# A change to a kernel

A Trainium2 kernel in Tile for eight cores. Each change is traced through the code before it is run; then its result is given, and at the end why.

## The inputs

From the reference program:

~~~python
kernel_name = 'mk_hybrid_d1_jaxref_r4_00306e'
~~~

The reference program's inputs, by name, type and shape, before any split over the cores:

~~~text
L0_attn_a_x: bfloat16 [1, 4096, 256]
L0_attn_a_Wq: bfloat16 [256, 256]
L0_attn_a_Wk: bfloat16 [256, 256]
L0_attn_a_Wv: bfloat16 [256, 256]
L0_attn_a_Wo: bfloat16 [256, 256]
L0_attn_a_bo: bfloat16 [256]
L0_attn_a_denom_bias: bfloat16 [1, 16, 1, 1]
L0_attn_b_q_proj_weight: bfloat16 [256, 256]
L0_attn_b_k_proj_weight: bfloat16 [256, 256]
L0_attn_b_v_proj_weight: bfloat16 [256, 256]
L0_attn_b_o_proj_weight: bfloat16 [256, 256]
L0_ffn_phi_w: bfloat16 [2048, 256]
L0_ffn_phi_b: bfloat16 [2048]
L0_ffn_expert_w: bfloat16 [64, 256, 256]
L0_ffn_expert_b: bfloat16 [64, 256]
~~~

## The kernel

This version passes the check below.

~~~python
from contextlib import ExitStack
import concourse.bass as bass
from concourse import mybir
BF = mybir.dt.bfloat16
F32 = mybir.dt.float32
ACTF = mybir.ActivationFunctionType
ALU = mybir.AluOpType
AX = mybir.AxisListType
ET = mybir.EngineType
G8 = [list(range(8))]
FULL = {"A": 1.08, "B": 1.25}
def input_shard_spec():
    m = ("core_a", "core_b", "hbm")
    return {
        "L0_attn_a_denom_bias": (None, m, None, None),
        "L0_ffn_expert_w": (m, None, None),
        "L0_ffn_expert_b": (m, None),
    }
def kernel(tc, ins, outs):
    nc = tc.nc
    V, S, G, PE, SP = nc.vector, nc.scalar, nc.gpsimd, nc.tensor, nc.sync
    out = outs[0]
    PSUM = bass.MemoryType.PSUM
    st = ExitStack()
    const = st.enter_context(tc.tile_pool(name="const", bufs=1))
    work = st.enter_context(tc.tile_pool(name="work", bufs=2))
    psO = st.enter_context(tc.tile_pool(name="psO", bufs=1, space=PSUM))
    pools = {}
    def banks(name, bufs, side=False):
        if "pool" in pools:
            pools.pop("stack").close()
        pools["stack"] = ExitStack()
        pools["side"] = side
        pools["pool"] = pools["stack"].enter_context(tc.tile_pool(name=name, bufs=bufs, space=PSUM))
    turns = [0]
    def mt(shape, dtype, name):
        turns[0] ^= 1
        if turns[0] and pools.get("side"):
            return pools["pool"].tile(shape, dtype, name=name, tag="side")
        return psO.tile(shape, dtype, name=name, tag="misc")
    def bank(shape, dtype=F32):
        return pools["pool"].tile(shape, dtype, name="bank")
    def warm(n, after=None):
        ps = psO.tile([128, 512], F32, name="ops")
        if after is not None:
            PE.matmul(ps[:, 0:128], lhsT=after, rhs=after, start=True, stop=True, skip_group_check=True)
        for _ in range(n):
            PE.matmul(ps[:], lhsT=nomask[:, 0:128], rhs=nomask[:], start=True, stop=True, skip_group_check=True)
    def exchange(dst, src, repeat=None, rearrange=None):
        with tc.collective(replica_groups=G8, shared_outs=[dst], sems=1) as cc:
            (recv,) = cc.sems
            inc = cc.remote_dma_broadcast_einops(
                dst, src, remote_sem=recv, repeat=repeat, rearrange=rearrange
            )
            cc.wait_inc(recv, inc, acquire=[dst])
    pid = SP.partition_id()
    x_sb = [const.tile([128, 256], F32, name="x_sb%d" % t) for t in range(4)]
    x_ld = [const.tile([128, 256], BF, name="x_ld%d" % t) for t in range(4)]
    xv = ins["L0_attn_a_x"][0].rearrange("(t r p) d -> t r p d", r=8, p=128)
    for t in range(4):
        SP.dma_start(out=x_ld[t][:], in_=xv[t, bass.ds(pid, 1)].rearrange("o p d -> (o p) d"))
    wn = {}
    wns = const.tile([128, 8, 2, 256], BF, name="wns", tag="wn")
    for key, nm, eng in (
        ("qA", "L0_attn_a_Wq", S), ("kA", "L0_attn_a_Wk", S), ("vA", "L0_attn_a_Wv", S),
        ("oA", "L0_attn_a_Wo", SP),
        ("qB", "L0_attn_b_q_proj_weight", None), ("kB", "L0_attn_b_k_proj_weight", None),
        ("vB", "L0_attn_b_v_proj_weight", None), ("oB", "L0_attn_b_o_proj_weight", None),
    ):
        t_ = wns[:, len(wn)]
        wn[key] = t_
        if eng is not None:
            eng.dma_start(out=t_, in_=ins[nm][:, :].rearrange("(o p) i -> p o i", p=128))
    phn = const.tile([128, 16, 256], BF, name="phn", tag="XTX")
    phb = const.tile([128, 2048], BF, name="phb")
    G.memset(phb[:], 0.0)
    ew = const.tile([128, 8, 2, 256], BF, name="ew")
    eb = const.tile([128, 2, 256], BF, name="eb")
    def late_loads():
        G.memset(phn[0:1, 0, 0:1], 0.0)
        SP.dma_start(out=phn[:], in_=ins["L0_ffn_phi_w"][:, :].rearrange("(o p) i -> p o i", p=128))
        SP.dma_start(out=phb[0:1, :], in_=ins["L0_ffn_phi_b"][:].partition_broadcast(1))
        yield 2
        for key, nm in (("qB", "L0_attn_b_q_proj_weight"), ("kB", "L0_attn_b_k_proj_weight"),
                        ("vB", "L0_attn_b_v_proj_weight"), ("oB", "L0_attn_b_o_proj_weight")):
            G.memset(wn[key][0:1, 0, 0:1], 0.0)
            SP.dma_start(out=wn[key], in_=ins[nm][:, :].rearrange("(o p) i -> p o i", p=128))
        G.memset(ew[0:1, 0, 0, 0:1], 0.0)
        SP.dma_start(out=ew[:], in_=ins["L0_ffn_expert_w"][:, :, :].rearrange("n (k p) h -> p n k h", p=128))
        G.memset(eb[:], 0.0)
        for n in range(8):
            SP.dma_start(out=eb[32 * (n % 4):32 * (n % 4) + 32, n // 4, :],
                         in_=ins["L0_ffn_expert_b"][n].partition_broadcast(32))
        for t in range(4):
            yield 1
            add_bias(t)
    def add_bias(t):
        G.tensor_tensor(out=x_sb[t][:], in0=x_ld[t][:], in1=bo[:], op=ALU.add)
    bo = const.tile([128, 256], BF, name="bo")
    SP.dma_start(out=bo[:], in_=ins["L0_attn_a_bo"][:].partition_broadcast(128))
    db_ld = const.tile([128, 2], BF, name="db_ld")
    SP.dma_start(out=db_ld[:], in_=ins["L0_attn_a_denom_bias"][0, :, 0, 0].partition_broadcast(128))
    edb = const.tile([128, 2], F32, name="edb")
    def diag_fill(ap, pattern, base):
        G.affine_select(out=ap, in_=ap, pattern=pattern, compare_op=ALU.not_equal, fill=1.0,
                        base=base, channel_multiplier=1)
    ident = const.tile([128, 128], BF, name="ident")
    V.memset(ident[:], 0.0)
    diag_fill(ident[:], [[-1, 128]], 0)
    ones = const.tile([128, 128], BF, name="ones")
    V.memset(ones[:], 1.0)
    mhalf = const.tile([128, 4], F32, name="mhalf")
    V.memset(mhalf[:], -0.5)
    tri = const.tile([128, 4, 128], BF, name="tri")
    V.memset(tri[:], 0.0)
    G.affine_select(out=tri[:], in_=tri[:], pattern=[[0, 4], [1, 128]], compare_op=ALU.is_ge, fill=-1e30,
                    base=0, channel_multiplier=-1)
    nomask = const.tile([128, 512], BF, name="nomask")
    V.memset(nomask[:], 0.0)
    QA = [const.tile([128, 8, 128], BF, name="QA%d" % t) for t in range(2)] * 2
    KA = [const.tile([128, 8, 128], BF, name="KA%d" % t) for t in range(2)] * 2
    VA = [const.tile([128, 8, 2, 32], BF, name="VA%d" % t) for t in range(4)]
    U32 = mybir.dt.uint32
    for t in range(4):
        if t < 2:
            V.memset(QA[t][:].bitcast(U32), 0)
            V.memset(KA[t][:].bitcast(U32), 0)
            for u in range(4):
                V.memset(KA[t][:, :, 32 * u + 16:32 * u + 18], 1.0)
        V.memset(VA[t][:].bitcast(U32), 0)
        G.memset(VA[t][:, :, :, 16:17], 1.0)
    fold = const.tile([128, 64], BF, name="fold")
    G.memset(fold[:], 0.0)
    diag_fill(fold[:], [[-1, 64]], 0)
    diag_fill(fold[:], [[-1, 64]], -64)
    QT = [const.tile([128, 8, 128], BF, name="QT%d" % t) for t in range(4)]
    KT = [const.tile([128, 8, 128], BF, name="KT%d" % t) for t in range(4)]
    S.activation(out=edb[:], in_=db_ld[:], func=ACTF.Exp)
    WT = {a: const.tile([128, 2, 8, 3, 32], BF, name="WT" + a) for a in "AB"}
    WoT = {a: const.tile([32, 8, 256], BF, name="WoT" + a) for a in "AB"}
    phT = const.tile([128, 2, 2048], BF, name="phT")
    def prep_qkv(a):
        for qi, q in enumerate("qkv"):
            w = wn[q + a]
            ps = bank([128, 2, 256], BF) if a == "A" else mt([128, 2, 256], BF, name="wps")
            for i in range(2):
                for o in range(2):
                    PE.transpose(ps[:, i, o * 128:(o + 1) * 128], w[:, o, i * 128:(i + 1) * 128], ident[:])
            src = ps[:].rearrange("p i (s c) -> p i s c", c=32)
            if a == "A":
                S.copy(out=WT[a][:, :, :, qi, :], in_=src)
            else:
                V.tensor_copy(out=WT[a][:, :, :, qi, :], in_=src)
            yield 1
    def prep_o(a):
        w = wn["o" + a]
        for rr in range(2):
            ps = mt([32, 4, 256], BF, name="wps2")
            for r in range(4):
                for o in range(2):
                    PE.transpose(ps[:, r, o * 128:(o + 1) * 128],
                                 w[:, o, (rr * 4 + r) * 32:(rr * 4 + r) * 32 + 32], ident[:])
            V.tensor_copy(out=WoT[a][:, rr * 4:rr * 4 + 4, :], in_=ps[:])
            yield 1
    def prep_phi():
        for i in range(2):
            for h in range(2):
                ps = mt([128, 1024], BF, name="wps3")
                for o in range(8):
                    PE.transpose(ps[:, o * 128:(o + 1) * 128], phn[:, h * 8 + o, i * 128:(i + 1) * 128], ident[:])
                V.tensor_copy(out=phT[:, i, h * 1024:(h + 1) * 1024], in_=ps[:])
                yield 1
    def ln_stats(xin):
        stats = work.tile([128, 6], F32, name="stats")
        mv = work.tile([128, 2], F32, name="mv")
        rstd = work.tile([128, 1], F32, name="rstd")
        V.bn_stats(out=stats[:], in_=xin)
        V.bn_aggr(out=mv[:], in_=stats[:])
        V.tensor_scalar(out=rstd[:], in0=mv[:, 1:2], scalar1=1e-5, scalar2=None, op0=ALU.add)
        G.tensor_tensor(out=rstd[:], in0=rstd[:], in1=mhalf[:, 0:1], op=ALU.pow)
        return mv, rstd
    def ln_norm(t, xin, st_):
        mv, rstd = st_
        xn = work.tile([128, 256], BF, name="xn%d" % t, bufs=1)
        V.tensor_scalar(out=xn[:], in0=xin, scalar1=mv[:, 0:1], scalar2=rstd[:],
                        op0=ALU.subtract, op1=ALU.mult)
        return xn
    def ln_turn(t, xn, ps, eng=None):
        for i in range(2):
            PE.transpose(ps[:, i], xn[:, i * 128:(i + 1) * 128], ident[:])
        xT = work.tile([128, 2, 128], BF, name="xT%d" % t, bufs=1)
        if eng is S:
            S.copy(out=xT[:], in_=ps[:])
        else:
            V.tensor_copy(out=xT[:], in_=ps[:])
        return xT
    RXt = [const.tile([128, 8, 96], BF, name="RX%d" % t) for t in range(2)]
    RX23 = const.tile([128, 8, 2, 96], BF, name="RX23")
    RX = [RXt[0][:], RXt[1][:], RX23[:, :, 0], RX23[:, :, 1]]
    def front_sum(a, t):
        if a == "A":
            return None
        return bank([128, 256])
    def front_stats(a, t, ps):
        xin = x_ld[t][:]
        if a == "B":
            V.tensor_tensor(out=x_sb[t][:], in0=x_sb[t][:], in1=ps[:], op=ALU.add)
            xin = x_sb[t][:]
        return xin, ln_stats(xin)
    def front_norm(a, t, ps):
        return ln_norm(t, *front_stats(a, t, ps))
    def qkv(a, xT, hf, ps, TXt, eng):
        for i in range(2):
            PE.matmul(ps[:], lhsT=xT[:, i], rhs=WT[a][:, i, 4 * hf:4 * hf + 4].rearrange("p s q c -> p (s q c)"),
                      start=(i == 0), stop=(i == 1))
        dst = TXt[:, 4 * hf:4 * hf + 4, :]
        if eng is S:
            S.copy(out=dst, in_=ps[:].rearrange("p (s c) -> p s c", c=96))
        else:
            V.tensor_copy(out=dst, in_=ps[:].rearrange("p (s c) -> p s c", c=96))
    def front_rest(a, xs, TX):
        for i in range(2):
            if i and a == "B":
                for lo in range(0, 16, 8):
                    ps = mt([128, 256], F32, name="cps")
                    combine_mm(3, ps[:], lo, lo + 8, True)
                    V.tensor_tensor(out=x_sb[3][:], in0=x_sb[3][:], in1=ps[:], op=ALU.add)
                    yield 1
                xs[1] = ln_norm(3, x_sb[3][:], ln_stats(x_sb[3][:]))
                yield 2
            xT = ln_turn(2 + i, xs[i], mt([128, 2, 128], BF, name="xtp"))
            yield 1
            for hf in range(2):
                qkv(a, xT, hf, mt([128, 384], F32, name="qkvps"), TX[:, :, i], V)
                yield 1
        exchange(RX23[:].rearrange("p r t f -> p r (t f)"), TX[:].rearrange("p r t f -> p r (t f)"),
                 rearrange="R p S f -> S p R f")
        yield 4
    def turn(src, dst, t):
        ps = mt([128, 8, 128], BF, name="btp")
        for u in range(8):
            PE.transpose(ps[:, u], src[t][:, u], ident[:])
        V.tensor_copy(out=dst[t][:], in_=ps[:])
    def row_max(t, QAv):
        neg = work.tile([128, 128], F32, name="neg", tag="xt", bufs=1)
        V.memset(neg[:], 0.0)
        G.affine_select(out=neg[:], in_=neg[:], pattern=[[-1, 128]], compare_op=ALU.is_ge, fill=-1e30,
                        base=0, channel_multiplier=1)
        for T in range(8):
            for h in range(2):
                rows = slice(32 * h, 32 * h + 16)
                nk = 8 * t + T + 1
                mxs = work.tile([128, 9], F32, name="mxs")
                n = 0
                for k0 in range(0, nk, 4):
                    w = min(4, nk - k0)
                    ps = mt([128, 512], F32, name="rmp")
                    PE.matmul(ps[:, 0:w * 128], lhsT=QT[t][rows, T],
                              rhs=KT[k0 // 8][rows, k0 % 8:k0 % 8 + w].rearrange("p t c -> p (t c)"),
                              start=True, stop=True)
                    if k0 + w == nk:
                        d = slice((w - 1) * 128, w * 128)
                        V.tensor_tensor(out=ps[:, d], in0=ps[:, d], in1=neg[:], op=ALU.add)
                    V.tensor_reduce(out=mxs[:, n:n + 1], in_=ps[:, 0:w * 128], axis=AX.X, op=ALU.max)
                    n += 1
                m = work.tile([128, 1], F32, name="mrow")
                hi = work.tile([128, 2], BF, name="mhi")
                V.tensor_reduce(out=m[:], in_=mxs[:, 0:n], axis=AX.X, op=ALU.max)
                V.tensor_scalar(out=hi[:, 0:1], in0=m[:], scalar1=-1.0, scalar2=None, op0=ALU.mult)
                V.scalar_tensor_tensor(out=hi[:, 1:2], in0=m[:], scalar=-1.0, in1=hi[:, 0:1],
                                       op0=ALU.mult, op1=ALU.subtract)
                for u in range(2):
                    V.tensor_copy(out=QAv[:, T, u, h, 16:18], in_=hi[:])
    def build(a, t):
        QAv = QA[t][:].rearrange("p T (u h c) -> p T u h c", u=2, h=2)
        KAv = KA[t][:].rearrange("p T (u h c) -> p T u h c", u=2, h=2)
        Rq = RX[t][:, :, 0:32].rearrange("p T (h c) -> p T h c", c=16)
        Rk = RX[t][:, :, 32:64].rearrange("p T (h c) -> p T h c", c=16)
        Rv = RX[t][:, :, 64:96].rearrange("p T (h c) -> p T h c", c=16)
        while pending(("build", t - 1)) or t > 1 and pending("front"):
            yield 1
        for u in range(2):
            (V if t == 0 else G).tensor_copy(out=KAv[:, :, u, :, 0:16], in_=Rk)
        for u in range(2):
            if t == 0:
                S.copy(out=QAv[:, :, u, :, 0:16], in_=Rq)
            else:
                G.tensor_copy(out=QAv[:, :, u, :, 0:16], in_=Rq)
        G.tensor_copy(out=VA[t][:, :, :, 0:16], in_=Rv)
        if a == "B" and not slow:
            own = work.tile([128, 8, 2, 16], F32, name="own", tag="thb", bufs=1)
            V.tensor_tensor(out=own[:], in0=Rq, in1=Rk, op=ALU.mult)
            owns = work.tile([128, 8, 2], F32, name="owns", bufs=1)
            V.tensor_reduce(out=owns[:], in_=own[:], axis=AX.X, op=ALU.add)
            for u in range(2):
                V.tensor_scalar(out=QAv[:, :, u, :, 16], in0=owns[:], scalar1=-1.0, scalar2=-240.0,
                                op0=ALU.mult, op1=ALU.add)
        yield 2
        if t == 0:
            for src, dst, eng in ((KA, KT, V), (QA, QT, S)):
                ps = bank([128, 8, 128], BF)
                for u in range(8):
                    PE.transpose(ps[:, u], src[t][:, u], ident[:])
                if eng is S:
                    S.copy(out=dst[t][:], in_=ps[:])
                else:
                    V.tensor_copy(out=dst[t][:], in_=ps[:])
        else:
            turn(KA, KT, t)
            yield 1
            turn(QA, QT, t)
        if slow:
            row_max(t, QAv)
            turn(QA, QT, t)
        yield 1
    OS = {}
    CHK = const.tile([128, 960], F32, name="CHK")
    DEN = CHK[:, 0:128].rearrange("p (a j k) -> p a j k", a=2, j=8)
    TOT = CHK[:, 128:192].rearrange("p (j k) -> p j k", j=8)
    SD = CHK[:, 192:704].rearrange("p (a t n) -> p a t n", a=2, t=4)
    SC = CHK[:, 704:960].rearrange("p (a t n) -> p a t n", a=2, t=4)
    slow = False
    queue, other = [], []
    over = [False]
    named = {}
    deferred = []
    def flush(due=1 << 30):
        while deferred and deferred[0][0] <= due:
            deferred.pop(0)[1]()
    clock = [0]
    def push(gen, name=None, front=False, to=None):
        ent = [gen, clock[0]]
        to = queue if to is None else to
        if front:
            to.insert(0, ent)
        else:
            to.append(ent)
        if name is not None:
            named[name] = ent
    def drain(name):
        ent = named.pop(name, None)
        for q in (queue, other):
            if ent in q:
                flush()
                for _ in ent[0]:
                    flush()
                q.remove(ent)
    def pending(name):
        return named.get(name) in queue or named.get(name) in other
    cols = [0]
    class Counted:
        def matmul(self, out, lhsT, rhs, **kw):
            cols[0] += rhs.free_size() * rhs.partition_size() // 128
            return nc.tensor.matmul(out, lhsT=lhsT, rhs=rhs, **kw)
        def transpose(self, out, in_, idn):
            cols[0] += in_.free_size()
            return nc.tensor.transpose(out, in_, idn)
    PE = Counted()
    def tick(n, steps=True):
        clock[0] += 1
        flush(clock[0])
        if steps:
            step(queue, True)
        step(other, False)
    def step(q, one):
        before = cols[0]
        for ent in list(q):
            if ent in q and ent[1] <= clock[0]:
                try:
                    ent[1] = clock[0] + (next(ent[0]) or 1)
                except StopIteration:
                    if ent in q:
                        q.remove(ent)
                if one and cols[0] > before:
                    break
    def attention(a):
        ai = "AB".index(a)
        caps = (3, 2) if a == "A" else (3, 3)
        flat = []
        for j in range(8):
            flat.append(("D1", j, 0, None))
            flat.append(("D2", j, 1, None))
            units = [(u % 2, u // 2) for u in range(8 * j)]
            first = 2 if a == "A" else 3
            m = -(-(8 * j + 3 - first) // sum(caps)) if j else 0
            sizes = list(caps) * m
            sizes[0:1] = [first] * len(sizes[0:1])
            if a == "B":
                sizes = [3] * (8 * j // 3) + [8 * j % 3] * (8 * j % 3 > 0)
            spare = sum(sizes) - 8 * j
            for p in range(len(sizes) - 1, 0, -1):
                if spare and sizes[p] == 3:
                    sizes[p] -= 1
                    spare -= 1
            assert sum(sizes) == 8 * j
            b = 0
            for n in sizes:
                grp = sorted(units[b:b + n])
                b += n
                flat.append(("off", j, int(b == n and a == "A"), grp))
            if a == "A" and not sizes:
                flat.append(("off", j, 1, []))
            if sizes or a == "A":
                flat[-1] = ("last",) + flat[-1][1:]
        bufs, b = [], 0
        for gr in flat:
            if gr[0] == "D1" and a == "A":
                b = 0
            bufs.append(b)
            b ^= 1
        def q_ap(g, j, lo, hi=4):
            r0 = 4 * (j % 2)
            return QT[j // 2][32 * g:32 * g + 32, r0 + lo:r0 + hi].rearrange("p t c -> p (t c)")
        def k_ap(g, kt):
            return KT[kt // 8][32 * g:32 * g + 32, kt % 8]
        def pieces(kind):
            if kind == "D1":
                return ([(h, d, 512 * h + 128 * d, 128, d, d + 1) for d in range(4) for h in range(2)]
                        + [(0, 1, 1024, 256, 2, 4)])
            return ([(h, d, 512 * h + off, w, lo, 4) for d, off, w, lo in ((0, 0, 384, 1), (2, 384, 128, 3))
                     for h in range(2)] + [(1, 1, 1024, 256, 2, 4)] * (a == "B"))
        def columns(gr):
            kind, j, gi, units = gr
            if kind in ("D1", "D2"):
                return 1280 if kind == "D1" or a == "B" else 1024
            return 1024 + 256 if gi else 512 * len(units)
        def do_qk(gr, i):
            kind, j, gi, units = gr
            b = bufs[i]
            ps = pools["pool"].tile([128, 512 * caps[b]], F32, name="sps%d" % b)
            if kind in ("off", "last"):
                for i, (h, kt) in enumerate(units):
                    g = (2 * kt + h) % 4
                    PE.matmul(ps[:, i * 512:(i + 1) * 512], lhsT=k_ap(g, kt), rhs=q_ap(g, j, 0),
                              start=True, stop=True, skip_group_check=True)
                if gi:
                    PE.matmul(ps[:, 1024:1280], lhsT=k_ap(3, 4 * j + 1), rhs=q_ap(3, j, 2), start=True, stop=True,
                              skip_group_check=True)
                return ps
            for h, d, off, w, lo, hi in pieces(kind):
                g = h + 2 * (w == 256)
                PE.matmul(ps[:, off:off + w], lhsT=k_ap(g, 4 * j + d), rhs=q_ap(g, j, lo, hi),
                          start=(off == 1024 or d == 0), stop=(kind == "D2" or w == 256), skip_group_check=True)
            if kind == "D1":
                for hh in range(2):
                    PE.matmul(ps[:, 512 * hh:512 * hh + 512], lhsT=ident[:],
                              rhs=tri[:].rearrange("p d c -> p (d c)"), start=False, stop=True, skip_group_check=True)
            return ps
        def vmax(o, i0, i1):
            V.tensor_tensor(out=o, in0=i0, in1=i1, op=ALU.max)
        def do_exp(gr, ps):
            kind, j, gi, units = gr
            n = columns(gr)
            pt = work.tile([128, 1536], BF, name="pt", bufs=6)
            lo = 0 if units is None or units else 1024
            S.activation(out=pt[:, lo:n], in_=ps[:, lo:n], func=ACTF.Exp, scale=0.25)
            return pt
        M, held = {}, {}
        def do_max(gr, pt, last):
            kind, j, gi, units = gr
            if kind == "D1":
                held["acc"] = work.tile([128, 2048], BF, name="acc")
                held["D1"] = pt
                held["live"] = set()
                held["folded"] = False
                M[j] = held["acc"][:, 512:1536].rearrange("p (h q) -> p h q", h=2)
                return
            m, acc, live = M[j], held["acc"], held["live"]
            if kind == "D2":
                d1 = held.pop("D1")
                t1 = d1[:, 0:1024].rearrange("p (h q) -> p h q", h=2)
                d2 = pt[:, 0:1024].rearrange("p (h q) -> p h q", h=2)
                vmax(m[:, :, 128:512], t1[:, :, 128:512], d2[:, :, 0:384])
                V.tensor_copy(out=m[:, :, 0:128], in_=t1[:, :, 0:128])
                vmax(m[:, 0, 256:512], m[:, 0, 256:512], d1[:, 1024:1280])
                vmax(m[:, :, 384:512], m[:, :, 384:512], d2[:, :, 384:512])
                return
            if gi:
                vmax(m[:, 1, 256:512], m[:, 1, 256:512], pt[:, 1024:1280])
            hs = [h for h, _ in units]
            if not hs:
                return
            lo = 512 if hs[0:2] == [0, 1] else 0
            n = 512 * len(hs)
            x = {0: 0, 1: 1536}.get(hs[1] if len(hs) == 3 else None)
            if x is not None and x not in live:
                live.add(x)
                vmax(acc[:, 512:1536], acc[:, 512:1536], pt[:, 512 - lo:1536 - lo])
                V.tensor_copy(out=acc[:, x:x + 512], in_=pt[:, x - lo:x - lo + 512])
            else:
                vmax(acc[:, lo:lo + n], acc[:, lo:lo + n], pt[:, 0:n])
            if last or kind == "last" and not held.get("folded"):
                for x in sorted(live):
                    h = x // 1536
                    vmax(m[:, h], m[:, h], acc[:, x:x + 512])
                held["folded"] = last
        def do_pv(gr, pt, ops, started):
            kind, j, gi, units = gr
            if kind in ("off", "last"):
                lst = [((2 * kt + h) % 4, h, kt, i * 512, 512, 0, 4) for i, (h, kt) in enumerate(units)]
                if gi:
                    lst.append((1 + 2 * (j > 0), 1, 4 * j + 1, 1024, 256, 2, 4))
            else:
                lst = [(h + 2 * (j > 0 and w != 128), h, 4 * j + d, off, w, lo, hi) for h, d, off, w, lo, hi in pieces(kind)]
            for g, h, kt, off, w, lo, hi in lst:
                PE.matmul(ops[32 * g:32 * g + 32, 128 * lo:128 * hi], lhsT=VA[kt // 8][:, kt % 8, h],
                          rhs=pt[:, off:off + w], start=g not in started, stop=True,
                          skip_group_check=True)
                started.add(g)
        def finish(j, osb):
            rows = 64 if j == 0 else 128
            yield 1
            if j == 7:
                warm(2)
            fps = mt([128, 4, 2, 32], F32, name="fps")
            for t in range(4):
                PE.matmul(fps[:, t], lhsT=osb[0:rows, t * 128:(t + 1) * 128], rhs=fold[0:rows], start=True, stop=True)
            if j == 7:
                warm(3)
            on = work.tile([128, 4, 2, 32], F32, name="on")
            if j == 7:
                S.copy(out=on[:], in_=fps[:])
            else:
                V.tensor_copy(out=on[:], in_=fps[:])
            den = DEN[:, ai, j].rearrange("p (t h) -> p t h", h=2)
            G.tensor_copy(out=den, in_=on[:, :, :, 16])
            rden = work.tile([128, 4, 2], F32, name="rden")
            if a == "A":
                yield 2
                mps = mt([128, 2, 4, 128], BF, name="mps")
                for h in range(2):
                    for t in range(4):
                        PE.transpose(mps[:, h, t], M[j][:, h, t * 128:(t + 1) * 128], ident[:])
                if j == 7:
                    warm(6)
                pm = work.tile([128, 2, 4], F32, name="pm")
                V.tensor_reduce(out=pm[:], in_=mps[:], axis=AX.X, op=ALU.max)
                tot = TOT[:, j].rearrange("p (t h) -> p t h", h=2)
                for h in range(2):
                    V.scalar_tensor_tensor(out=tot[:, :, h], in0=pm[:, h], scalar=edb[:, h:h + 1],
                                           in1=on[:, :, h, 16], op0=ALU.mult, op1=ALU.add)
                V.reciprocal(out=rden[:], in_=tot)
            else:
                V.reciprocal(out=rden[:], in_=on[:, :, :, 16])
            ob = work.tile([128, 4, 2, 16], BF, name="ob")
            V.tensor_tensor(out=ob[:], in0=on[:, :, :, 0:16],
                            in1=rden[:].unsqueeze(3).broadcast_to([128, 4, 2, 16]), op=ALU.mult)
            yield 6 if a == "A" else 2
            tps = mt([32, 4, 128], BF, name="tps")
            for t in range(4):
                PE.transpose(tps[:, t], ob[:, t].rearrange("p h c -> p (h c)"), ident[:])
            if j % 2 == 0:
                OS[j // 2] = work.tile([32, 8, 128], BF, name="OS")
            V.tensor_copy(out=OS[j // 2][:, 4 * (j % 2):4 * (j % 2) + 4], in_=tps[:])
        pss = {}
        def qk(i):
            for t in range(1, flat[i][1] // 2 + 1):
                if t > 1:
                    drain("front")
                drain(("build", t))
            pss[i] = do_qk(flat[i], i)
        over[0] = False
        qk(0)
        qk(1)
        warm(4)
        ops, started = None, None
        for i, gr in enumerate(flat):
            kind, j = gr[0:2]
            pt = do_exp(gr, pss.pop(i))
            if i + 2 < len(flat):
                qk(i + 2)
            if ops is None:
                ops, started = psO.tile([128, 512], F32, name="ops"), set()
            do_pv(gr, pt, ops, started)
            before = cols[0]
            end = kind == "last" or kind == "D2" and j == 0 and a == "B"
            if end:
                rows = 64 if j == 0 else 128
                osb = work.tile([128, 512], BF, name="osb")
                if j == 7:
                    S.copy(out=osb[0:rows], in_=ops[0:rows])
                else:
                    V.tensor_copy(out=osb[0:rows], in_=ops[0:rows])
                ops = None
            if a == "A":
                nxt = flat[i + 1] if i + 1 < len(flat) else gr
                do_max(gr, pt, kind == "off" and nxt[0] == "last" and [h for h, _ in nxt[3]] in ([0], [0, 1]))
            if end:
                if j >= 2:
                    drain(("finish", j - 2))
                drain(("finish", j - 1))
                push(finish(j, osb), ("finish", j), front=True)
                if j % 2:
                    if j < 7:
                        push(post(a, j // 2), ("post", j // 2))
                        if j == 3:
                            push(early(a), "early")
                            if a == "A" and not slow:
                                push(prep_qkv("B"))
                                push(prep_o("B"))
            tick(1, i < len(flat) - 2)
            side = cols[0] - before
            exp_ns, pe_ns = 210 + 0.73 * columns(gr), 750 + 0.55 * side
            lack = int(FULL[a] * max(exp_ns, pe_ns)) - side - 128 * len(gr[3] or "0123") - 512
            fill = 4 if i < 4 else min(8, -(-lack // 128))
            for n in (min(fill, 4), fill - 4):
                if n > 0 and not end:
                    PE.matmul(ops[0:32, 0:128 * n], lhsT=VA[0][:, 0, 0], rhs=nomask[:, 0:128 * n], start=False,
                              stop=True, skip_group_check=True)
        drain(("finish", 7))
        OT = spread(3)
        over[0] = True
        for _ in range(64):
            if not (other or deferred):
                break
            tick(1, False)
        return OT
    E = [const.tile([128, 2048], BF, name="E%d" % t) for t in range(4)]
    D = E[0:3] + [const.tile([128, 2048], BF, name="D3")]
    CT = const.tile([128, 16, 4, 128], BF, name="CT")
    xns = {}
    ys = []
    xTs = {}
    def logits(ps, xT, q):
        for i in range(2):
            PE.matmul(ps[:], lhsT=xT[:, i], rhs=phT[:, i, q * 512:(q + 1) * 512], start=(i == 0), stop=False)
        PE.matmul(ps[:], lhsT=ones[:], rhs=phb[:, q * 512:(q + 1) * 512], start=False, stop=True)
    def project(a, t, OT, ps):
        for r in range(8):
            PE.matmul(ps, lhsT=OT[:, r], rhs=WoT[a][:, r], start=(r == 0), stop=(r == 7))
        V.tensor_tensor(out=x_sb[t][:], in0=x_sb[t][:], in1=ps, op=ALU.add)
    def spread(t):
        OT = work.tile([32, 8, 128], BF, name="OT")
        exchange(OT[:], OS[t][:], rearrange="R p S f -> S p R f")
        return OT
    def expo(t, q, ps):
        if slow:
            shifted_exp(t, q, ps)
        else:
            S.activation(out=E[t][:, q * 512:(q + 1) * 512], in_=ps, func=ACTF.Exp)
    def post(a, t):
        ai = "AB".index(a)
        while pending(("finish", 2 * t + 1)):
            yield 1
        drain(("finish", 2 * t + 1))
        drain(("prep_o", a))
        OT = spread(t)
        yield 5
        ps = mt([128, 256], F32, name="opps")
        project(a, t, OT, ps[:])
        st_ = ln_stats(x_sb[t][:])
        yield 2
        xns[t] = xn = ln_norm(t, x_sb[t][:], st_)
        yield 3 if a == "A" else 2
        xTs[t] = ln_turn(t, xn, mt([128, 2, 128], BF, name="xtp"))
        drain("prep_phi")
        yield 3 if a == "A" else 1
        for q in range(4):
            ps = mt([128, 512], F32, name="lps2")
            logits(ps, xTs[t], q)
            deferred.append((clock[0] + (2 if a == "A" else 1), lambda q=q, ps=ps: expo(t, q, ps[:])))
            yield 1
        yield 2
        push(post_b(a, t), ("post_b", t), to=other)
    def post_b(a, t):
        ai = "AB".index(a)
        while any(pending((p, u)) for p in ("post", "post_b", "turn") for u in range(t)):
            yield 1
        eng = V if a == "B" else G
        Ev = E[t][:].rearrange("p (n k) -> p n k", k=32)
        Dv = D[t][:].rearrange("p (n k) -> p n k", k=32)
        Cn = cn[t] = work.tile([128, 2048], BF, name="Cn", bufs=1)
        Ec = E[t]
        if slow:
            Ec = Cn
            shifted_exp_c(t, Cn)
        Ecv, Cv = (z[:].rearrange("p (n k) -> p n k", k=32) for z in (Ec, Cn))
        with nc.allow_low_precision("softmax sums"):
            c1 = work.tile([128, 1024], BF, name="c1", tag="s1", bufs=1)
            for q in range(2):
                w = slice(512 * q, 512 * q + 512)
                eng.tensor_tensor(out=c1[:, w], in0=Ec[:, w], in1=Ec[:, 1024 + 512 * q:1536 + 512 * q], op=ALU.add)
                yield 1
            c2 = work.tile([128, 512], BF, name="c2", bufs=1)
            eng.tensor_tensor(out=c2[:], in0=c1[:, 0:512], in1=c1[:, 512:1024], op=ALU.add)
            yield 1
            s1 = work.tile([128, 64, 16], BF, name="s1", bufs=1)
            for q in range(2):
                e = slice(32 * q, 32 * q + 32)
                eng.tensor_tensor(out=s1[:, e], in0=Ev[:, e, 0:16], in1=Ev[:, e, 16:32], op=ALU.add)
                yield 1
            s2 = work.tile([128, 64, 8], BF, name="s2", bufs=1)
            eng.tensor_tensor(out=s2[:], in0=s1[:, :, 0:8], in1=s1[:, :, 8:16], op=ALU.add)
            V.tensor_reduce(out=SC[:, ai, t], in_=c2[:].rearrange("p (n k) -> p k n", k=32), axis=AX.X, op=ALU.add)
            rsc = work.tile([128, 32], BF, name="rsc")
            V.reciprocal(out=rsc[:], in_=SC[:, ai, t])
            yield 2
            V.tensor_reduce(out=SD[:, ai, t], in_=s2[:], axis=AX.X, op=ALU.add)
            rsd = work.tile([128, 64], F32, name="rsd")
            V.reciprocal(out=rsd[:], in_=SD[:, ai, t])
            for q in range(4):
                e = slice(16 * q, 16 * q + 16)
                (V if over[0] else G).tensor_tensor(out=Cv[:, e], in0=Ecv[:, e], in1=rsc[:].unsqueeze(1).broadcast_to([128, 16, 32]),
                                op=ALU.mult)
                yield 1
            for q in range(4):
                e = slice(16 * q, 16 * q + 16)
                (V if over[0] and q < 3 else G).tensor_tensor(out=Dv[:, e], in0=Ev[:, e], in1=rsd[:, e].unsqueeze(2).broadcast_to([128, 16, 32]),
                                op=ALU.mult)
                yield 1
        push(turn_both(t), ("turn", t))
    def turn_both(t):
        for h in range(2):
            turn_c(t, h)
            yield 1
    def post_last(a, OT):
        ai = "AB".index(a)
        t = 3
        warm(2, OS[3][:, 7])
        ps = bank([128, 256])
        project(a, t, OT, ps[:])
        st_ = ln_stats(x_sb[t][:])
        drain("early")
        warm(8 if a == "A" else 3)
        xns[t] = xn = ln_norm(t, x_sb[t][:], st_)
        xTs[t] = ln_turn(t, xn, bank([128, 2, 128], BF))
        XT_ = const.tile([128, 8, 512], BF, name="XT_", tag="XTX")
        Ev = E[t][:].rearrange("p (n k) -> p n k", k=32)
        Dv = D[t][:].rearrange("p (n k) -> p n k", k=32)
        rsd = work.tile([128, 64], F32, name="rsd")
        warm(2)
        for q in range(4):
            ps = bank([128, 512])
            logits(ps, xTs[t], q)
            expo(t, q, ps[:])
        for q in range(4):
            e = slice(16 * q, 16 * q + 16)
            V.tensor_reduce(out=SD[:, ai, t, e], in_=Ev[:, e], axis=AX.X, op=ALU.add)
            V.reciprocal(out=rsd[:, e], in_=SD[:, ai, t, e])
            (G if q in (0, 2) else V).tensor_tensor(out=Dv[:, e], in0=Ev[:, e],
                                              in1=rsd[:, e].unsqueeze(2).broadcast_to([128, 16, 32]), op=ALU.mult)
        for q in range(4):
            for s_ in (2 * q, 2 * q + 1):
                ps = bank([128, 512])
                for u in range(2):
                    c = 2 * s_ + u
                    for i, tt in enumerate((2, 3)):
                        PE.matmul(ps[:, 256 * u:256 * u + 256], lhsT=D[tt][:, c * 128:(c + 1) * 128], rhs=xns[tt][:],
                                  start=(i == 0), stop=(i == 1), skip_group_check=True)
                if s_ in (3, 7):
                    V.tensor_copy(out=XT_[:, s_], in_=ps[:])
                else:
                    S.copy(out=XT_[:, s_], in_=ps[:])
        XR = const.tile([128, 8, 512], BF, name="XR", tag="XR")
        exchange(XR[:], XT_[:], rearrange="R p S f -> S p R f")
        while queue or other or deferred:
            tick(1)
        return XR
    xe = const.tile([128, 512], BF, name="xe")
    def early(a):
        while any(pending((p, t)) for t in range(2) for p in ("post", "post_b", "turn")):
            yield 1
        XT_ = const.tile([128, 8, 512], BF, name="XT_", tag="XTX")
        XR = const.tile([128, 8, 512], BF, name="XR", tag="XR")
        yield 2
        for s_ in range(8):
            ps = mt([128, 2, 256], F32, name="xps")
            for u in range(2):
                c = 2 * s_ + u
                for t in range(2):
                    PE.matmul(ps[:, u], lhsT=D[t][:, c * 128:(c + 1) * 128], rhs=xns[t][:], start=(t == 0), stop=(t == 1))
            V.tensor_copy(out=XT_[:, s_], in_=ps[:].rearrange("p u d -> p (u d)"))
            yield 1
        exchange(XR[:], XT_[:], rearrange="R p S f -> S p R f")
        yield 5
        ps = mt([128, 512], F32, name="xes")
        for r in range(8):
            PE.matmul(ps[:], lhsT=ident[:], rhs=XR[:, r], start=(r == 0), stop=(r == 7))
        if over[0]:
            S.copy(out=xe[:], in_=ps[:])
        else:
            V.tensor_copy(out=xe[:], in_=ps[:])
    mcs = {}
    def shifted_exp(t, q, ps):
        md = work.tile([128, 16], F32, name="md")
        lt = work.tile([128, 512], F32, name="lt", tag="xt", bufs=1)
        V.tensor_reduce(out=md[:], in_=ps[:].rearrange("p (n k) -> p n k", k=32), axis=AX.X, op=ALU.max)
        V.tensor_tensor(out=lt[:].rearrange("p (n k) -> p n k", k=32), in0=ps[:].rearrange("p (n k) -> p n k", k=32),
                        in1=md[:].unsqueeze(2).broadcast_to([128, 16, 32]), op=ALU.subtract)
        S.activation(out=E[t][:, q * 512:(q + 1) * 512], in_=lt[:], func=ACTF.Exp)
        mq = work.tile([128, 32], F32, name="mq")
        V.tensor_reduce(out=mq[:], in_=ps[:].rearrange("p (n k) -> p k n", k=32), axis=AX.X, op=ALU.max)
        if q == 0:
            mcs[t] = work.tile([128, 32], F32, name="mc")
            V.tensor_copy(out=mcs[t][:], in_=mq[:])
        else:
            V.tensor_tensor(out=mcs[t][:], in0=mcs[t][:], in1=mq[:], op=ALU.max)
    def shifted_exp_c(t, dst):
        for q in range(4):
            ps = mt([128, 512], F32, name="lps2")
            logits(ps, xTs[t], q)
            lt = work.tile([128, 512], F32, name="lt", tag="xt", bufs=1)
            V.tensor_tensor(out=lt[:].rearrange("p (n k) -> p n k", k=32),
                            in0=ps[:].rearrange("p (n k) -> p n k", k=32),
                            in1=mcs[t][:].unsqueeze(1).broadcast_to([128, 16, 32]), op=ALU.subtract)
            S.activation(out=dst[:, q * 512:(q + 1) * 512], in_=lt[:], func=ACTF.Exp)
    cn = {}
    def sums_c(t, eng):
        Cn = cn[t] = work.tile([128, 2048], BF, name="Cn", bufs=1)
        Ec = E[t]
        if slow:
            Ec = Cn
            shifted_exp_c(t, Cn)
        c1 = work.tile([128, 1024], BF, name="c1", tag="s1", bufs=1)
        eng.tensor_tensor(out=c1[:], in0=Ec[:, 0:1024], in1=Ec[:, 1024:2048], op=ALU.add)
        c2 = work.tile([128, 512], BF, name="c2", bufs=1)
        eng.tensor_tensor(out=c2[:], in0=c1[:, 0:512], in1=c1[:, 512:1024], op=ALU.add)
        return c2
    def scale_c(ai, t, c2, eng):
        V.tensor_reduce(out=SC[:, ai, t], in_=c2[:].rearrange("p (n k) -> p k n", k=32), axis=AX.X, op=ALU.add)
        rsc = work.tile([128, 32], BF, name="rsc")
        V.reciprocal(out=rsc[:], in_=SC[:, ai, t])
        eng.tensor_tensor(
            out=cn[t][:].rearrange("p (n k) -> p n k", k=32),
            in0=(cn[t] if slow else E[t])[:].rearrange("p (n k) -> p n k", k=32),
            in1=rsc[:].unsqueeze(1).broadcast_to([128, 64, 32]), op=ALU.mult)
    def turn_c(t, h):
        ps = mt([128, 8, 128], BF, name="ctp")
        for c in range(8):
            PE.transpose(ps[:, c], cn[t][:, (8 * h + c) * 128:(8 * h + c + 1) * 128], ident[:])
        if over[0]:
            S.copy(out=CT[:, 8 * h:8 * h + 8, t], in_=ps[:])
        else:
            V.tensor_copy(out=CT[:, 8 * h:8 * h + 8, t], in_=ps[:])
    def post_c_last(a):
        with nc.allow_low_precision("softmax sums"):
            scale_c("AB".index(a), 3, sums_c(3, V), V)
    def turn_c_last():
        for h in range(2):
            ps = bank([128, 8, 128], BF)
            for c in range(8):
                PE.transpose(ps[:, c], cn[3][:, (8 * h + c) * 128:(8 * h + c + 1) * 128], ident[:])
            S.copy(out=CT[:, 8 * h:8 * h + 8, 3], in_=ps[:])
    def experts2(a, XR):
        yb = work.tile([128, 2, 256], BF, name="yb", bufs=1)
        warm(10)
        xt = work.tile([128, 2, 256], F32, name="xt", bufs=1)
        stats = work.tile([128, 2, 6], F32, name="stats2")
        mv = work.tile([128, 2, 2], F32, name="mv2")
        rstd = work.tile([128, 2], F32, name="rstd2")
        nmr = work.tile([128, 2], F32, name="nmr")
        thb = work.tile([128, 2, 256], BF, name="thb", bufs=1)
        thT = work.tile([128, 2, 256], BF, name="thT", bufs=1)
        sps = [bank([128, 256]) for u in range(2)]
        for u in range(2):
            PE.matmul(sps[u][:], lhsT=ident[:], rhs=xe[:, 256 * u:256 * u + 256], start=True, stop=False)
        for u in range(2):
            for r in range(8):
                PE.matmul(sps[u][:], lhsT=ident[:], rhs=XR[:, r, 256 * u:256 * u + 256], start=False, stop=(r == 7))
            one = slice(u, u + 1)
            V.tensor_scalar(out=xt[:, u], in0=sps[u][:], scalar1=-33000.0, scalar2=65000.0, op0=ALU.max, op1=ALU.min)
            V.bn_stats(out=stats[:, u], in_=xt[:, u])
            V.bn_aggr(out=mv[:, u], in_=stats[:, u])
            V.tensor_scalar(out=rstd[:, one], in0=mv[:, u, 1:2], scalar1=1e-5, scalar2=None, op0=ALU.add)
            G.tensor_tensor(out=rstd[:, one], in0=rstd[:, one], in1=mhalf[:, 0:1], op=ALU.pow)
        for u in range(2):
            one = slice(u, u + 1)
            V.scalar_tensor_tensor(out=nmr[:, one], in0=mv[:, u, 0:1], scalar=-1.0, in1=rstd[:, one],
                                   op0=ALU.mult, op1=ALU.mult)
            S.activation(out=thb[:, u], in_=xt[:, u], func=ACTF.Tanh, scale=rstd[:, one], bias=nmr[:, one])
        turn_c_last()
        warm(3)
        for u in range(2):
            tp = bank([128, 2, 128], BF)
            for i in range(2):
                PE.transpose(tp[:, i], thb[:, u, i * 128:(i + 1) * 128], ident[:])
            V.tensor_copy(out=thT[:, :, u * 128:u * 128 + 128], in_=tp[:])
            warm(1)
            yp = bank([128, 256])
            for n in range(4 * u, 4 * u + 4):
                for i in range(2):
                    PE.matmul(yp[32 * (n % 4):32 * (n % 4) + 32], lhsT=thT[:, i, n * 32:(n + 1) * 32],
                              rhs=ew[:, n, i], start=(i == 0), stop=(i == 1), skip_group_check=True)
            V.tensor_tensor(out=yb[:, u], in0=yp[:], in1=eb[:, u], op=ALU.add)
        YR = const.tile([128, 2, 8, 256], BF, name="YR", tag="XR")
        with tc.collective(replica_groups=G8, shared_outs=[YR[:, 0], YR[:, 1]], sems=2) as cc:
            incs = [cc.remote_dma_broadcast_einops(YR[:, u], yb[:, u], remote_sem=cc.sems[u], repeat="R p f -> S p R f")
                    for u in range(2)]
            for u in range(2):
                cc.wait_inc(cc.sems[u], incs[u], acquire=[YR[:, u]])
        ys.append(YR)
        warm(4)
        if a == "B":
            in_range(flag[:])
    flag = const.tile([128, 2], BF, name="flag")
    def in_range(dst):
        ok = work.tile([128, 960], BF, name="ok", tag="s1", bufs=1)
        V.tensor_scalar(out=ok[:], in0=CHK[:], scalar1=1e35, scalar2=None, op0=ALU.is_le)
        V.scalar_tensor_tensor(out=ok[:], in0=CHK[:], scalar=1e-30, in1=ok[:], op0=ALU.is_ge, op1=ALU.mult)
        okm = work.tile([128, 1], BF, name="okm")
        V.tensor_reduce(out=okm[:], in_=ok[:], axis=AX.X, op=ALU.min)
        V.tensor_scalar(out=dst, in0=okm[:].broadcast_to([128, 2]), scalar1=0.5, scalar2=None, op0=ALU.is_lt)
    def out_of_range(flags):
        ps = mt([128, 8], F32, name="flp")
        PE.matmul(ps[:], lhsT=ones[:], rhs=flags, start=True, stop=True)
        fl = work.tile([128, 1], F32, name="fl")
        V.tensor_reduce(out=fl[:], in_=ps[:], axis=AX.X, op=ALU.add)
        fi = work.tile([128, 1], mybir.dt.int32, name="fi")
        V.tensor_copy(out=fi[:], in_=fl[:])
        return nc.values_load(fi[0:1, 0:1], min_val=0, max_val=1024)
    def combine_mm(t, ps, lo=0, hi=16, part=False):
        order = [2 * r + u for u in range(2) for r in range(8)]
        for n in range(lo, hi):
            c = order[n]
            PE.matmul(ps, lhsT=CT[:, c, t], rhs=ys[-1][:, c % 2, c // 2], start=(n == (lo if part else 0)),
                      stop=(n == (hi - 1 if part else 15)))
    def network():
        for a in "AB":
            TX = [work.tile([128, 8, 96], BF, name="TX%d" % t, bufs=1) for t in range(2)]
            TX23 = work.tile([128, 8, 2, 96], BF, name="TX23", bufs=1)
            if a == "A":
                banks("tail0", 6)
            with tc.manual_schedule(engines={ET.PE, ET.DVE, ET.Activation}):
                if a == "A":
                    if slow:
                        for t in range(4):
                            add_bias(t)
                    else:
                        warm(7)
                        for _ in prep_qkv("A"):
                            pass
                        warm(2)
                sums = [front_sum(a, t) for t in range(2)]
                if a == "B":
                    for lo, hi, t in ((0, 16, 0), (0, 16, 1)):
                        combine_mm(t, sums[t][:], lo, hi)
                xs = [front_norm(a, t, sums[t]) for t in range(2)]
                first = build(a, 0)
                xT = ln_turn(0, xs[0], bank([128, 2, 128], BF), S)
                warm(2)
                for hf in range(2):
                    qkv(a, xT, hf, bank([128, 384]), TX[0][:], S)
                exchange(RX[0], TX[0][:], rearrange="R p S f -> S p R f")
                if a == "B":
                    sums.append(bank([128, 256]))
                    combine_mm(2, sums[2][:], 0, 8)
                xT = ln_turn(1, xs[1], bank([128, 2, 128], BF), S)
                if a == "B":
                    combine_mm(2, sums[2][:], 8, 16)
                else:
                    warm(2)
                next(first)
                for hf in range(2):
                    qkv(a, xT, hf, bank([128, 384]), TX[1][:], S)
                exchange(RX[1], TX[1][:], rearrange="R p S f -> S p R f")
                warm(5 if a == "A" else 1)
                for _ in first:
                    pass
                sts = front_stats(a, 2, sums[-1])
                if a == "A":
                    sts3 = front_stats(a, 3, None)
                xs[0] = ln_norm(2, *sts)
                if a == "A":
                    xs[1] = ln_norm(3, *sts3)
            push(build(a, 1), ("build", 1))
            push(front_rest(a, xs, TX23), "front")
            for t in range(2, 4):
                push(build(a, t), ("build", t))
            if a == "A" and not slow:
                push(late_loads(), to=other)
                push(prep_o("A"), ("prep_o", "A"))
                push(prep_phi(), "prep_phi")
            banks("psS" + a, 1, side=(a == "A"))
            with tc.manual_schedule(engines={ET.PE, ET.Activation, ET.DVE, ET.Pool}):
                OT = attention(a)
            banks("tail" + a, 6)
            with tc.manual_schedule(engines={ET.PE, ET.DVE}):
                XR = post_last(a, OT)
                post_c_last(a)
                experts2(a, XR)
        ov = out[0].rearrange("(t r p) d -> t p r d", r=8, p=128)
        fo = [work.tile([128, 258], BF, name="fo%d" % t, tag="pt", bufs=6) for t in range(4)]
        FO = [const.tile([128, 2, 8, 258], BF, name="FO%d" % i, tag=("XTX", "wn")[i]) for i in range(2)]
        dst = [FO[t // 2][:, t % 2] for t in range(4)]
        for t in range(3):
            V.memset(fo[t][:, 256:258], 0.0)
        V.tensor_copy(out=fo[3][:, 256:258], in_=flag[:])
        for t in range(4):
            ps = bank([128, 256])
            combine_mm(t, ps[:])
            V.tensor_tensor(out=fo[t][:, 0:256], in0=x_sb[t][:], in1=ps[:], op=ALU.add)
        with tc.collective(replica_groups=G8, shared_outs=dst, sems=4) as cc:
            incs = {}
            for kind, t in (("send", 0), ("send", 1), ("wait", 0), ("send", 2), ("wait", 1), ("send", 3), ("wait", 2),
                            ("wait", 3)):
                if kind == "send":
                    incs[t] = cc.remote_dma_broadcast_einops(dst[t], fo[t][:], remote_sem=cc.sems[t],
                                                             repeat="R p f -> S p R f")
                else:
                    cc.wait_inc(cc.sems[t], incs[t], acquire=[dst[t]])
        for t in range(4):
            (SP, S)[t % 2].dma_start(out=ov[t], in_=dst[t][:, :, 0:256])
        pools["stack"].close()
        pools.clear()
        return FO[1][:, 1, :, 256]
    bad = out_of_range(network())
    slow = True
    with tc.If(bad > 0):
        network()
    st.close()
~~~

## The check

Each version is built for the chip and then run in the instruction-level simulator with its race detector on. The run must end, and the outputs must be finite and agree with the reference within bounds. A version can fail by a data race, a semaphore race, a deadlock, NaN or inf, wrong values, a read of memory that it has not written, or a refusal by the build. The simulator fills memory that was never written with NaN and refuses most reads of bytes that still belong to an earlier tile. Tile gives a tile its slot at its first write; tiles of one tag take their slots in the order in which the code first writes them, while other ready work may be reordered; a deadlock over slots is found when the kernel is built.

## Change 1, to the kernel above

~~~diff
--- before.py
+++ after.py
@@ -654,12 +654,12 @@
         yield 3 if a == "A" else 2
         xTs[t] = ln_turn(t, xn, mt([128, 2, 128], BF, name="xtp"))
         drain("prep_phi")
-        yield 3 if a == "A" else 1
+        yield 3
         for q in range(4):
             ps = mt([128, 512], F32, name="lps2")
             logits(ps, xTs[t], q)
-            deferred.append((clock[0] + (2 if a == "A" else 1), lambda q=q, ps=ps: expo(t, q, ps[:])))
-            yield 1
+            deferred.append((clock[0] + 2, lambda q=q, ps=ps: expo(t, q, ps[:])))
+            yield 1 if a == "A" else 2
         yield 2
         push(post_b(a, t), ("post_b", t), to=other)
     def post_b(a, t):
~~~

### Trace

1. The hunk lies in `post(a, t)`. Line 1 sets the wait before the logits to 3 for both halves (B had 1). Line 2 sets the due time of `expo` to `clock[0] + 2` (B had +1). Line 3 makes B yield 2 between quarters (was 1). Arm A is unchanged. The objects touched are the `lps2` tiles from `mt`, `deferred`, `E[t]`, and the pace of `queue`. No shape, index or semaphore changes.

2. PSUM slots in B. `banks("psS" + a, 1, side=(a == "A"))` gives no side slot, so every `mt` returns `psO.tile(..., tag="misc")` with `bufs=1`. `sps0` and `sps1` take 3 banks each, `ops` and `misc` one each: 8 banks. Each lps2 tile therefore owns the only misc slot until its deferred reader has run.

3. Do consecutive quarters collide? Logits at tick c are due at c+2, and the generator resumes at c+2. `tick` runs `flush(clock[0])` before `step(queue, True)`, so the reader of q is emitted before the logits of q+1. This closes between quarters. It leaves tick c+1, where another generator may take misc while the reader is still unemitted. Previously the flush at c+1 preceded that step.

4. Does the slower post miss the end of attention? B has 2, 5, 8, 10, 13, 16, 18, 21 groups for j = 0..7, 93 ticks, with ends at 2, 7, 15, 25, 38, 54, 72, 93. Running the queue by hand:
 - `post(0)` spreads at 11, projects at 17, turns at 21, and issues logits at 24, 30, 32, 34; `post_b(0)` starts at 38 and pushes its turn at 53.
 - `post(1)` spreads at 31, projects at 36, turns at 40, logits at 43, 45, 47, 49; `post_b(1)` really starts at 58, once turn 0 has left.
 - `post(2)` is pushed at 54, spreads at 58, projects at 63, normalises at 65, turns at 67, logits at 70, 72, 74, 76; `post_b(2)` starts at 80.
 - `early` starts at 80. `post_b(2)` ends near 95 within the 64 extra ticks.
 So `D[2]` and `xns[2]` are written before `post_last` reads them, and `drain("early")` does not spin.

5. Who takes misc inside the new window? At tick 72, `post(2)` issues q=1, due 74. The same tick ends j=6: `push(finish(j, osb), ("finish", j), front=True)`; finish 6 yields 1. At tick 73 the flush finds nothing due, and finish 6 does `fps = mt(...)`, four matmuls, then `V.tensor_copy(out=on[:], in_=fps[:])`. No `drain` between them finds a live entry, so none flushes. Tick 75 repeats it: finish 6's `tps` comes between q=2 (74) and its reader (76). Tick 77 again: turn 1's `ctp` precedes q=3's reader at 78.

6. Is that fatal in the fast network? There `expo` is only `S.activation(... in_=ps ...)`. The fps matmul waits for the ACT reader of q=1. ACT has the next group's `do_exp` ahead of it, and that group's scores were issued two groups earlier (`qk(i + 2)`), before the fps matmul. No cycle results; only PE stalls.

7. Is it fatal in the second network? `slow = True` and `network()` are traced under `tc.If(bad > 0)` whatever the data, so their slots are allocated at build. There `expo` calls `shifted_exp`, which reads ps with `V.tensor_reduce` and `V.tensor_tensor`. The tick counts stay the same: `row_max` adds no yield, and `shifted_exp_c` runs in `other`.
 Attention is under `manual_schedule(engines={ET.PE, ET.Activation, ET.DVE, ET.Pool})`, which fixes code order on VectorE. At tick 73, VectorE's `tensor_copy(on, fps)` precedes q=1's `tensor_reduce`. The copy needs the fps matmul; that matmul needs the misc slot; the slot needs q=1's VectorE readers; those stand behind the copy. This is a closed cycle.

8. Does anything break the cycle? Step 2 gives no second misc slot, and no flush intervenes between ticks 72 and 74. Before the change q=1's reader was emitted in the tick after its logits, ahead of that tick's queue step. Half A keeps its +2 but alternates two slots and is unaltered. Remaining places: `E[t]` is still filled before `post_b`, since its push comes 2 ticks after the last flush.

9. Forecast: the fast path keeps its order and values. The slow network, always traced, gets a slot cycle between PE and VectorE in half B, first at finish 6 against quarter 1 of `post(2)`, with two further instances close behind. It is independent of data and is found when the kernel is built, so a deadlock is expected.

Verdict before the run: it deadlocks (chance of passing: 7 in 100).

### Result

The version deadlocked.

~~~text
concourse.bass_interp.DeadlockException: Deadlock detected!
Tile fps_12338 (needed by I-12339, InstMatmult from kernel.py::354) is waiting for a slot of tag 'misc' of pool 'psO' (bufs=1); all of that tag's slots are held by lps2_12317.
If the tiles on a line above must be live at the same time, raise bufs= for their tag or give some of them another tag.
Core 0, ins I-12340, InstMatmult from kernel.py::354 deadlocked waiting for instruction I-12339, InstMatmult from kernel.py::354 to start in instruction I-12340
Core 0, ins I-12341, InstMatmult from kernel.py::354 deadlocked waiting for instruction I-12340, InstMatmult from kernel.py::354 to start in instruction I-12341
Core 0, ins I-12344, InstTensorCopy from kernel.py::524 deadlocked waiting for instruction I-12340, InstMatmult from kernel.py::354 to complete in instruction I-12344
Core 0, ins I-12344, InstTensorCopy from kernel.py::524 deadlocked waiting for instruction I-12342, InstMatmult from kernel.py::354 to complete in instruction I-12344
Core 0, ins I-12344, InstTensorCopy from kernel.py::524 deadlocked waiting for inst
~~~

## Trying a fix

Step 7 found this fault: `fps_12338` waits for `misc` (bufs=1), held by `lps2_12317`, and copy I-12344 waits for I-12340 behind it. The `clock[0] + 2` line set it off. Half B needs the reader emitted before the next queue step; eight full banks allow no second slot.

~~~diff
--- before.py
+++ after.py
@@ -659,5 +659,5 @@
             ps = mt([128, 512], F32, name="lps2")
             logits(ps, xTs[t], q)
-            deferred.append((clock[0] + 2, lambda q=q, ps=ps: expo(t, q, ps[:])))
+            deferred.append((clock[0] + (2 if a == "A" else 1), lambda q=q, ps=ps: expo(t, q, ps[:])))
             yield 1 if a == "A" else 2
         yield 2
~~~

At due c+1, `flush(clock[0])` emits each quarter's reader before `finish` or `turn_both` can take `misc`, so ticks 73, 75 and 77 close in both networks. The slower yields stay. Their risk is `shifted_exp_c` in `other` taking `misc` in a logits tick; the traced starts 38, 58 and 80 miss the logits at 43 to 49 and 70 to 76. A miscounted tick could still expose a hidden cycle, but a pass is likely. Chance of passing: 90 in 100.

The patched version passed the check.

The run confirms that the cycle is gone once half B's due time is +1; the patched version was not run on a chip. The patch cures the fault: each reader is emitted ahead of the next queue step. It gives up the longer reader delay in half B and keeps `yield 3` and the 2-tick spacing.

## Why change 1 failed

The deciding rule comes from the code: `tick` flushes due readers before it steps the queue, and `manual_schedule` fixes VectorE's order; the single slot is also in the message. Before the change, a due time of +1 in half B emitted each `lps2` reader before any later queue step could ask for `misc`. The printed part stops before the reader's wait behind the copy; that link is read from the code.

On a chip. The build stops while the instructions are being ordered, so no program exists and nothing reaches a chip.

The trace in hindsight. The forecast of the deadlock was right, and steps 5 and 7 decided it. Step 6 rightly separated the ScalarE reader, which closes no cycle.

The message settles that a `fps` tile meets a slot held by `lps2`. Finish 6 at tick 73, and the second network, rest on the count and on the code, since the message prints neither tick nor network. The later instances at ticks 75 and 77 were not run as separate cases.

To carry over. When a deferred reader of a tile from a one-slot tag is delayed, list every generator that can take that tag on the ticks in between, and check whether the reader's engine, in each traced arm including `slow`, then stands behind work that needs the slot.
